# A change to a kernel

A Trainium2 kernel in raw Bass. Each change is traced through the code before it is run; then its result is given, and at the end why.

## The inputs

From the reference program:

~~~python
kernel_name = 'mk_seq_preln_d1_jaxref_r4_826e3a'
_drawn_inputs = setup_inputs
def setup_inputs(seed: int=0):
    np.random.seed(seed)
    _w = jnp.asarray
    def _L0_attn_setup():
        import jax, jax.numpy as jnp
        import numpy as np
        import math
        B, N, E, D = (4, 2048, 256, 64)
        key = jax.random.key(seed)
        kx, kq, kk, kv, ko = jax.random.split(key, 5)
        x = jax.random.normal(kx, (B, N, E), dtype=jnp.float32)
        wq = jnp.sign(jax.random.normal(kq, (D, E), dtype=jnp.float32)) / math.sqrt(E)
        wk = jnp.sign(jax.random.normal(kk, (D, E), dtype=jnp.float32)) / math.sqrt(E)
        wv = jnp.sign(jax.random.normal(kv, (D, E), dtype=jnp.float32)) / math.sqrt(E)
        wo = jnp.sign(jax.random.normal(ko, (E, D), dtype=jnp.float32)) / math.sqrt(D)
        return {'x': x, 'wq': wq, 'wk': wk, 'wv': wv, 'wo': wo}
    _L0_attn_in = _L0_attn_setup()
    def _L0_ffn_setup():
        import jax, jax.numpy as jnp
        import numpy as np
        import math
        BETA = 0.9
        THRESHOLD = 1.0
        NUM_STEPS = 5
        ALPHA = 2.0
        @jax.custom_vjp
        def spike_fn(u):
            return (u > 0).astype(u.dtype)
        def _spike_fwd(u):
            return (spike_fn(u), u)
        def _spike_bwd(u, g):
            s = jnp.pi / 2.0 * ALPHA * u
            return (g * (ALPHA / 2.0) / (1.0 + s * s),)
        spike_fn.defvjp(_spike_fwd, _spike_bwd)
        key = jax.random.key(seed)
        k1, k2, k3 = jax.random.split(key, 3)
        n_embd = 256
        x = jax.random.normal(k1, (4, 512, n_embd), dtype=jnp.float32)
        W_fc = jax.random.normal(k2, (4 * n_embd, n_embd), dtype=jnp.float32) / math.sqrt(n_embd)
        W_proj = jax.random.normal(k3, (n_embd, 4 * n_embd), dtype=jnp.float32) / math.sqrt(4 * n_embd)
        return {'x': x, 'W_fc': W_fc, 'W_proj': W_proj}
    _L0_ffn_in = _L0_ffn_setup()
    _d = {'L0_attn_x': _L0_attn_in['x'], 'L0_attn_wq': _L0_attn_in['wq'], 'L0_attn_wk': _L0_attn_in['wk'], 'L0_attn_wv': _L0_attn_in['wv'], 'L0_attn_wo': _L0_attn_in['wo'], 'L0_ffn_W_fc': _L0_ffn_in['W_fc'], 'L0_ffn_W_proj': _L0_ffn_in['W_proj']}
    _x0 = _d['L0_attn_x']
    _d['L0_attn_x'] = jax.random.normal(jax.random.fold_in(jax.random.key(seed), 1), (8, 1024, 256), dtype=_x0.dtype)
    del _x0
    return _d
def setup_inputs(seed=0):
    import zlib
    import numpy as np
    out = dict(_drawn_inputs(seed))
    spreads = {}
    factors = {}
    for name, (base, spread) in spreads.items():
        noise = np.random.default_rng([zlib.crc32(name.encode()), seed]).standard_normal(out[name].shape)
        drawn = base * np.exp(spread * noise) if base else spread * noise
        out[name] = jnp.asarray(drawn.astype(out[name].dtype))
    for name, factor in factors.items():
        out[name] = (out[name] * factor).astype(out[name].dtype)
    return out
~~~

## The kernel

This version passes the check below. Parts that the changes do not touch are left out, as marked.

~~~python
import concourse.bass as bass
from concourse import mybir
from contextlib import ExitStack
import math
import numpy as np
BATCHES, SEQ, EMB, HEAD, HID = 8, 1024, 256, 64, 1024
P = 128
GROUP = 512
TILES = GROUP // P
GROUPS = BATCHES * SEQ // GROUP
PER_BATCH = SEQ // GROUP
EC = EMB // P
FC = HID // P
GE = TILES * EMB
RING = 4
EPS = 1e-5
ATT_SCALE = math.sqrt(3.0 / HEAD)
BETA, THRESHOLD, NUM_STEPS = 0.9, 1.0, 5
UNROLL = 4
# ... lines 20 to 30 left out
        low, high = (int(np.float32(v).view(np.int32)) for v in (0.01, 4.0))
# ... lines 32 to 39 left out
def build(nc, x, w_kv, w_qq, w_o, w_up, w_down, out):
    f32, f32r = mybir.dt.float32, mybir.dt.float32r
    ACT, ALU = mybir.ActivationFunctionType, mybir.AluOpType
    THETA = spike_thresholds()
    x_d = x.rearrange("(g p t) e -> g p (t e)", p=P, t=TILES)
    x_blocks = x.rearrange("(g b q t) (k i e) -> g i k q t b e", b=4, q=32, t=TILES, k=EC, i=4)
    out_d = out.rearrange("(g p t) e -> g p (t e)", p=P, t=TILES)
    with ExitStack() as ctx:
        def sb(name, shape, dt=f32):
            return ctx.enter_context(nc.sbuf_tensor(name, shape, dt))
        def bank(name):
            return ctx.enter_context(nc.psum_tensor(name, [P, 512], f32))
        def sem(name):
            return ctx.enter_context(nc.semaphore(name))
# ... lines 54 to 58 left out
        wup_h, wup_l = (sb(f"wup_{s}", [P, EC, HID], f32r) for s in "hl")
        wdn_h, wdn_l = (sb(f"wdn_{s}", [P, FC, EMB], f32r) for s in "hl")
        ident = sb("ident", [P, P])
# ... lines 62 to 68 stand in the diff
        kvT = sb("kvT", [P, GROUP])
        kv_scaled = sb("kv_scaled", [P, GROUP])
        x_block = sb("x_block", [P, EC * GROUP])
        kv = sb("kv", [P, TILES, 2, 2, HEAD], f32r)
# ... lines 73 to 76 left out
        hid = sb("hid", [P, 4, GROUP])
        hid_h, hid_l = (sb(f"hid_{s}", [P, 2, FC, GROUP], f32r) for s in "hl")
        wup_raw = hid[:, :, :].rearrange("p s n -> p (s n)")
# ... lines 80 to 90 stand in the diff
        work_ps = [bank(f"work_ps{n}") for n in range(2)]
        kv_ps = bank("kv_ps")
# ... lines 93 to 95 left out
        def turn_banks(n):
            return (work_ps, hid_ps, y_ps)[n]
# ... lines 98 to 106 stand in the diff
            return {1: y_ps[0]}.get(n, kv_ps) if isinstance(r, int) else kv_ps
        last_banks = work_ps + hid_ps
        first_pair_loaded = sem("first_pair_loaded")
        x_block_loaded = sem("x_block_loaded")
        x_turn, first_x_turn = sem("x_turn"), sem("first_x_turn")
        x_loaded = [sem(f"x_loaded{n}") for n in range(RING)]
        x1_free = [sem(f"x1_free{n}") for n in range(RING)]
        w_loaded = {n: sem(f"w_loaded_{n}") for n in ("kv", "qq", "o", "up", "down")}
        ident_zero, ident_ready, half_ready = sem("ident_zero"), sem("ident_ready"), sem("half_ready")
        averager_ready, mean_done = sem("averager_ready"), sem("mean_done")
# ... lines 117 to 129 stand in the diff
        kv_turned, kv_in_scale, kv_high, kv_ready = sem("kv_turned"), sem("kv_in_scale"), sem("kv_high"), sem("kv_ready")
        q_done, q_high, q_rest, q_ready = sem("q_done"), sem("q_high"), sem("q_rest"), sem("q_ready")
        energy_done, energy_out, energy_ready = sem("energy_done"), sem("energy_out"), sem("energy_ready")
        eo_done, eo_high, eo_ready = sem("eo_done"), sem("eo_high"), sem("eo_ready")
        att_done, x1_ready = sem("att_done"), sem("x1_ready")
        up_done, relu_done, hid_done = sem("up_done"), sem("relu_done"), sem("hid_done")
        hid_high, hid_ready = sem("hid_high"), sem("hid_ready")
        y_done, count_step, out_ready = sem("y_done"), sem("count_step"), sem("out_ready")
        last_y_done, last_step = sem("last_y_done"), sem("last_step")
        y_free = sem("y_free")
        def counted(r, first, per_round):
            assert first > 0 or isinstance(r, int), first
            return r * per_round + first
        def upto(r, n, per=1, plus=0):
            return counted(r, per * n + plus, per * UNROLL)
# ... lines 145 to 148 left out
        BLOCK_LOADS = 16 * 4 * EC
        BY_MATMUL = 3
# ... lines 151 to 153 left out
        def there(r, n):
            return not isinstance(r, int) or 0 <= n < GROUPS
        def is_first(r, i):
            return isinstance(r, int) and i == 0
        def is_last(r, n):
            return isinstance(r, int) and n == GROUPS - 1
        def lane(r, n, which):
            return 1 if isinstance(r, int) and n == 1 else which
        def closes_batch(n):
            return n % PER_BATCH == PER_BATCH - 1
        block = ctx.enter_context(nc.Block())
        @block.sync
        def _(sp):
            def load(r, n):
# ... lines 168 to 181 stand in the diff
            def store_last(first, end):
                sp.wait_ge(last_step, end * (NUM_STEPS + 1))
# ... lines 184 to 195 stand in the diff
                sp.dma_start(xs[:, 0, cols], x_d[0, :, cols]).then_inc(loaded, 16)
            sp.dma_start(wqq_raw[:, :], w_qq).then_inc(w_loaded["qq"], 16)
            load(0, 1)
            sp.dma_start(wup_raw, w_up).then_inc(w_loaded["up"], 16)
            sp.dma_start(wdn_raw, w_down).then_inc(w_loaded["down"], 16)
# ... lines 201 to 208 stand in the diff
            store_last(3, 4)
            for n, s in enumerate(x1_free):
                sp.wait_ge(s, 16 * (GROUPS // RING + 1 + 2 * (n == (GROUPS - 1) % RING)))
        @block.gpsimd
        def _(pool):
# ... lines 214 to 229 stand in the diff
                nc.gpsimd.tensor_tensor(low[:, chunks, :], raw.rearrange("p (k n) -> p k n", k=low.shape[1])[:, chunks, :],
                                        high[:, chunks, :].bitcast(f32), ALU.subtract).then_inc(ready, 1)
# ... lines 232 to 237 left out
            def low_half(r, i, c):
                pool.wait_ge(hid_high, upto(r, i, FC, c + 1))
                nc.gpsimd.tensor_tensor(hid_l[:, i % 2, c, :], hid[:, c % 4, :], hid_h[:, i % 2, c, :].bitcast(f32),
                                        ALU.subtract).then_inc(hid_ready, 1)
# ... lines 242 to 263 stand in the diff
            def high_half_of_weights(centred, raw, high, out_high):
                act.wait_ge(centred, 1)
                nc.scalar.activation(high[:, :, :], raw, ACT.Copy).then_inc(out_high, 1)
            def half_of_columns(loaded, raw, high, out_high, h):
                act.wait_ge(loaded, 16)
                chunks = slice(h * high.shape[1] // 2, (h + 1) * high.shape[1] // 2)
                nc.scalar.activation(high[:, chunks, :], raw.rearrange("p (k n) -> p k n", k=high.shape[1])[:, chunks, :],
                                     ACT.Copy).then_inc(out_high, 1)
            def rectify(r, i, c):
                act.wait_ge(up_done, upto(r, i, FC, c + 1))
                if there(r, i - 1) or c > 1:
                    act.wait_ge(hid_done, upto(r, i, FC, c - 1))
# ... lines 276 to 281 stand in the diff
            def high_half(r, i, c):
                act.wait_ge(hid_done, upto(r, i, FC, c + 1))
                nc.scalar.activation(hid_h[:, i % 2, c, :], hid[:, c % 4, :], ACT.Copy).then_inc(hid_high, 1)
            def kvT_out(r, n):
                act.wait_ge(kvT_done, upto(r, n + 1))
                if there(r, n - 1):
                    act.wait_ge(kv_turned, upto(r, n))
                nc.scalar.activation(kvT[:, :], kv_bank(r, n)[:, :], ACT.Copy).then_inc(kvT_ready, 1)
            def kv_high_half(r, n):
                act.wait_ge(kv_in_scale, upto(r, n + 1))
                if there(r, n - 1):
                    act.wait_ge(energy_done, upto(r, n))
                src = kv_scaled[:, :].rearrange("p (a d) -> p a d", d=HEAD)
                dst = kv[:, :, :, 0, :].rearrange("p t s d -> p (t s) d")
                nc.scalar.activation(dst, src, ACT.Copy).then_inc(kv_high, 1)
# ... lines 297 to 301 left out
            def energy_first_half(r, n):
                act.wait_ge(energy_done, upto(r, n + 1))
                if there(r, n - PER_BATCH):
                    act.wait_ge(energy_ready, upto_batches(r, n - 1))
                nc.scalar.activation(energy_half[:, :], e_ps[:, 0:HEAD], ACT.Copy, scale=ATT_SCALE)\
                    .then_inc(energy_out, 1)
            def eo_high_half(r, n):
                act.wait_ge(eo_done, upto_batches(r, n + 1))
                if there(r, n - 2):
                    act.wait_ge(att_done, upto(r, n - 1))
                nc.scalar.activation(eo_h[:, :], e_ps[:, 0:EMB], ACT.Copy).then_inc(eo_high, 1)
            def xT_high_half(r, n):
# ... lines 314 to 317 left out
                if there(r, n - 2):
                    act.wait_ge(q_done, upto(r, n - 1))
# ... lines 320 to 330 stand in the diff
                    if c:
                        high_half(0, 0, c - 1)
# ... lines 333 to 336 left out
                    if c == 2:
                        kvT_out(0, 2)
                    if c == 3:
# ... lines 340 to 348 stand in the diff
                if is_first(r, i):
                    first_step()
                    return
                for c in range(FC):
# ... lines 353 to 355 left out
                            high_half(r, i, c - 1)
                        square(r, i, c)
# ... lines 358 to 394 stand in the diff
        def _(dve):
            def as_f32(half):
                return half.bitcast(f32)
# ... lines 398 to 400 left out
            def low_half_of_weights(out_high, raw, high, low, ready):
                dve.wait_ge(out_high, 1)
                nc.vector.tensor_tensor(low[:, :, :], raw.rearrange("p (k n) -> p k n", k=low.shape[1]),
                                        as_f32(high[:, :, :]), ALU.subtract).then_inc(ready, 1)
            def centre_weights(loaded, raw, first, centred):
                dve.wait_ge(loaded, 16)
                dve.wait_ge(mean_done, first + 1)
                w = raw.rearrange("p (k n) -> p k n", k=EC)
                mean = (y_ps[0], e_ps)[first][:, 0:2 * HEAD].unsqueeze(1).broadcast_to([P, EC, 2 * HEAD])
# ... lines 410 to 416 stand in the diff
                    dve.wait_ge(q_ready, 3 if isinstance(r, int) and n == 2 else upto(r, n))
                by_token = rstd1[:, n % RING, :].unsqueeze(2).broadcast_to([P, TILES, 2 * HEAD])
                nc.vector.tensor_tensor(kv_scaled[:, :].rearrange("p (t d) -> p t d", t=TILES),
                                        kv_bank(r, n)[:, :].rearrange("p (t d) -> p t d", t=TILES),
                                        by_token, ALU.mult).then_inc(kv_in_scale, 1)
            def kv_low_half(r, n):
                dve.wait_ge(kv_high, upto(r, n + 1))
                src = kv_scaled[:, :].rearrange("p (a d) -> p a d", d=HEAD)
# ... lines 425 to 463 stand in the diff
                for t in range(TILES):
                    cols = slice(t * EMB, (t + 1) * EMB)
                    att = work_ps[t // 2][:, (t % 2) * EMB:(t % 2 + 1) * EMB]
                    last = nc.vector.scalar_tensor_tensor(x1[:, n % RING, cols], att, rstd1[:, n % RING, t:t + 1],
                                                          xs[:, n % RING, cols], ALU.mult, ALU.add)
                last.then_inc(x1_ready, 1)
                dve.wait_ge(x1_ready, upto(r, n + 1))
            def xT_low_half(r, n):
                for k in range(EC):
                    dve.wait_ge(xT_high, upto(r, n, EC, k + 1))
                    last = nc.vector.tensor_tensor(xT_l[:, n % 2, k, :], x_turned(r, n, k),
                                                   as_f32(xT_h[:, n % 2, k, :]), ALU.subtract)
                last.then_inc(xT_ready, 1)
# ... lines 477 to 489 stand in the diff
                if there(r, n - 1):
# ... lines 491 to 507 left out
                    .then_inc(eo_ready, 1)
# ... lines 509 to 520 stand in the diff
                    if 2 <= o < PAIR_OPS - 1:
                        dve.wait_ge(count_step, upto(r, n, 2 * COUNTED, pair * COUNTED + o - 1))
# ... lines 523 to 531 stand in the diff
                                                       x1[:, n % RING, cols], ALU.mult, ALU.add)\
                            .then_inc(out_ready if o == PAIR_OPS - 1 else count_step, 1)
            def last_spikes(t):
                cols = slice(t * EMB, (t + 1) * EMB)
                acc, mine = cnt[:, t // 2, t % 2, :], x1[:, (GROUPS - 1) % RING, cols]
# ... lines 537 to 546 stand in the diff
                    .then_inc(last_step, 1)
            def first_moments(r, n):
                if isinstance(r, int) and n == 0:
# ... lines 550 to 569 stand in the diff
                if is_first(r, i):
                    first_step()
                    return
# ... lines 573 to 579 stand in the diff
                    energy_sum(r, i + 2)
                if there(r, i - 2):
# ... lines 582 to 607 stand in the diff
            low_half_of_weights(wkv_high, wkv_raw[:, :], wkv_h, wkv_l, wkv_ready)
            xT_low_half(0, 0)
            dve.wait_ge(wq_high, 1)
            nc.vector.tensor_tensor(wq_hl[:, :, 1, :], wqq_raw.rearrange("p (k s n) -> p k s n", k=EC, s=2)[:, :, 0, :], as_f32(wq_hl[:, :, 0, :]),
                                    ALU.subtract).then_inc(wq_ready, 1)
# ... lines 613 to 628 stand in the diff
        def _(pe):
            mm = nc.tensor.matmul
# ... lines 631 to 635 left out
            def keep_warm(rounds, idle=y_ps[1]):
                with pe.Fori(0, rounds) as _:
                    for _ in range(UNROLL):
                        nc.tensor.transpose(idle[:, 0:P], ident[:, :], ident[:, :])
# ... lines 640 to 651 left out
            def average_weights(loaded, raw, first):
                pe.wait_ge(loaded, 16)
                for k in range(EC):
# ... lines 655 to 669 stand in the diff
                    pe.wait_ge(kv_ready, upto(r, n))
# ... lines 671 to 682 left out
            def project_q(r, n):
                if isinstance(r, int) and n < 3:
# ... lines 685 to 691 stand in the diff
                    mm(q_bank(r, n)[0:HEAD, :], wq_hl[:, k, 0, :], xT_l[:, n % 2, k, :], start=False, stop=False)
                last = mm(q_bank(r, n)[:, :], both[1], xT_h[:, n % 2, 1, :], start=False, stop=True)
# ... lines 694 to 710 left out
            def attend(r, n):
                pe.wait_ge(eo_ready, upto_batches(r, n + PER_BATCH))
                pe.wait_ge(q_ready, upto(r, n + 2 if there(r, n + 1) and not (isinstance(r, int) and n == 1) else n + 1))
                for t in range(TILES):
# ... lines 715 to 717 left out
                    last = mm(dst, q, eo_l[:, :], start=False, stop=True)
                last.then_inc(att_done, 1)
# ... lines 720 to 727 stand in the diff
                    cols = slice(c * P, (c + 1) * P)
                    last = three(hid_ps[c % 2][:, :], (wup_h[:, k, cols], wup_l[:, k, cols]),
# ... lines 730 to 756 left out
            def first_step():
                for c in range(FC):
# ... lines 759 to 765 left out
                    if c == 3:
# ... lines 767 to 776 stand in the diff
                if is_first(r, i):
# ... lines 778 to 787 left out
                for c in range(FC):
                    if there(r, i):
                        project_up(r, i, c)
                    if there(r, i - 1):
# ... lines 792 to 808 stand in the diff
            average_weights(w_loaded["kv"], wkv_raw, 0)
# ... lines 810 to 813 left out
            project_kv(0, 0)
# ... lines 815 to 831 stand in the diff
    from concourse.bass_utils import run_bass_kernel_spmd
    def chunks(w):
        rows, n = w.shape
# ... lines 835 to 852 left out
~~~

## The check

Each version is built for the chip and then run in the instruction-level simulator with its race detector on. The run must end, and the outputs must be finite and agree with the reference within bounds. A version can fail by a data race, a semaphore race, a deadlock, NaN or inf, wrong values, a read of memory that it has not written, or a refusal by the build. The simulator fills memory that was never written with NaN and refuses most reads of bytes that still belong to an earlier tile. The race detector takes semaphore waits and drains, with what follows from them, as order. Queue order serves between TensorE's matmuls and transposes, except in the row-tile case below; on another engine it does not order a compute instruction's write after an earlier compute instruction's read, whatever the distance. It also counts as data races, when nothing orders them, two engines on one PSUM bank and 32-partition quadrant, reads included; two matmuls from different row tiles of one tiling mode into one bank and quadrant; and two Pool instructions in which different Q7 cores both read or both write the same 16 partitions, the cores being counted from each operand's start partition. A wait on an engine's compute instruction covers its earlier compute instructions. Most reads of SBUF or PSUM bytes last written under another tensor's name are refused, padding included.

## Change 1, to the kernel above

~~~diff
--- before.py
+++ after.py
@@ -62,7 +62,7 @@
         averager = sb("averager", [P, P])
         xs = sb("xs", [P, RING, GE])
         x1 = sb("x1", [P, RING, GE])
-        x2n = sb("x2n", [P, GE])
+        turned = sb("turned", [P, GE])
         xT_h, xT_l = (sb(f"xT_{s}", [P, 2, EC, GROUP], f32r) for s in "hl")
         x2T_h, x2T_l = (sb(f"x2T_{s}", [P, 2, EC, GROUP], f32r) for s in "hl")
         qT = sb("qT", [P, 2, GROUP], f32r)
@@ -80,11 +80,13 @@
         wdn_raw = x1[:, 2:4, :].rearrange("p s n -> p (s n)")
         cnt = sb("cnt", [P, 2, 2, EMB])
         credit = sb("credit", [P, 1 + RING + 2])
-        stat = [sb(f"stat{n}", [P, TILES, 6]) for n in (1, 2)]
-        mv = [sb(f"mv{n}", [P, TILES, 2]) for n in (1, 2)]
-        ve = [sb(f"ve{n}", [P, TILES]) for n in (1, 2)]
+        stat = [sb(f"stat{n}", [P, TILES, 6]) for n in range(3)]
+        mv = [sb(f"mv{n}", [P, TILES, 2]) for n in range(3)]
+        ve = [sb(f"ve{n}", [P, TILES]) for n in range(2)]
+        x1_blocks = nc.dram_tensor("x1_blocks", (2, 4, 32, TILES * EC, 4, 32), f32, kind="Internal").ap()
         rstd1 = sb("rstd1", [P, RING, TILES])
-        rstd2 = sb("rstd2", [P, TILES])
+        theta = sb("theta", [P, NUM_STEPS])
+        bound = sb("bound", [P, RING, TILES, NUM_STEPS])
         neg_half = sb("neg_half", [P, TILES])
         hid_ps = [bank(f"hid_ps{n}") for n in range(2)]
         y_ps = [bank(f"y_ps{n}") for n in range(2)]
@@ -98,9 +100,13 @@
         def x_turned(r, n, k):
             if by_matmul(r, n):
                 return turn_banks(n)[k][:, :]
-            return x2n[:, k * GROUP:(k + 1) * GROUP]
-        def turn2_banks(r, n):
-            return {0: y_ps}.get(n, work_ps) if isinstance(r, int) else work_ps
+            return turned[:, k * GROUP:(k + 1) * GROUP]
+        def x1_by_matmul(n):
+            return n < 2
+        def x1_turned(n, k):
+            if x1_by_matmul(n):
+                return (y_ps, work_ps)[n][k][:, :].rearrange("p (t n) -> p t n", t=TILES)
+            return turned[:, :].rearrange("p (t k n) -> p k t n", t=TILES, k=EC)[:, k, :, :]
         def q_bank(r, n):
             return {0: work_ps[1], 2: y_ps[1]}.get(n, work_ps[0]) if isinstance(r, int) else work_ps[0]
         def kv_bank(r, n):
@@ -117,13 +123,16 @@
         wkv_centred, wq_centred = sem("wkv_centred"), sem("wq_centred")
         wkv_high, wkv_ready = sem("wkv_high"), sem("wkv_ready")
         wq_high, wq_ready = sem("wq_high"), sem("wq_ready")
+        wup_mean, wup_centred = sem("wup_mean"), sem("wup_centred")
         wup_high, wup_ready = sem("wup_high"), sem("wup_ready")
         wdn_high, wdn_ready = sem("wdn_high"), sem("wdn_ready")
         stats_done = [sem(f"stats{n}_done") for n in (1, 2)]
-        moments_ready = [sem(f"moments{n}_ready") for n in (1, 2)]
+        moments_ready = sem("moments_ready")
         aggregated = [sem(f"moments{n}_aggregated") for n in (1, 2)]
-        rstd_ready = [sem(f"rstd{n}_ready") for n in (1, 2)]
-        x2n_ready, x2n_turned = sem("x2n_ready"), sem("x2n_turned")
+        rstd_ready = sem("rstd_ready")
+        theta_ready, bound_ready = sem("theta_ready"), sem("bound_ready")
+        x1_turn, first_x1_turn = sem("x1_turn"), sem("first_x1_turn")
+        x1_blocks_written, x1_blocks_back = sem("x1_blocks_written"), sem("x1_blocks_back")
         xT_high, xT_ready = sem("xT_high"), sem("xT_ready")
         x2T_high, x2T_ready = sem("x2T_high"), sem("x2T_ready")
         kvT_done, kvT_ready = sem("kvT_done"), sem("kvT_ready")
@@ -168,14 +177,29 @@
                 if there(r, n - RING):
                     sp.wait_ge(x1_ready, upto(r, n - RING + 1))
                 sp.dma_start(xs[:, n % RING, :], x_d[r * UNROLL + n, :, :]).then_inc(x_loaded[n % RING], 16)
-            def load_blocks(r, n):
-                if not isinstance(r, int) or n > BY_MATMUL:
-                    sp.wait_ge(x_turn, upto(r, n - BY_MATMUL))
+            def load_blocks(n):
+                if n > BY_MATMUL:
+                    sp.wait_ge(x_turn, n - BY_MATMUL)
+                if not x1_by_matmul(n - 3):
+                    sp.wait_ge(x1_turn, n - 4)
                 for i in range(4):
                     for k in range(EC):
                         dst = x_block[32 * i:32 * (i + 1), k * GROUP:(k + 1) * GROUP]
-                        sp.dma_start(dst.rearrange("q (t b e) -> q t b e", t=TILES, b=4), x_blocks[r * UNROLL + n, i, k])\
+                        sp.dma_start(dst.rearrange("q (t b e) -> q t b e", t=TILES, b=4), x_blocks[n, i, k])\
                             .then_inc(x_block_loaded, 16)
+            def scatter_x1(n):
+                sp.wait_ge(x1_ready, n + 1)
+                if n >= 4:
+                    sp.wait_ge(x1_blocks_back, 16 * (n - 3))
+                for b in range(4):
+                    src = x1[32 * b:32 * (b + 1), n % RING, :].rearrange("q (s i e) -> q s i e", s=TILES * EC, i=4)
+                    sp.dma_start(x1_blocks[n % 2, :, :, :, b, :].rearrange("i q s e -> q s i e"), src)\
+                        .then_inc(x1_blocks_written, 16)
+            def gather_x1(n):
+                sp.wait_ge(x1_blocks_written, 64 * (n - 1))
+                sp.wait_ge(x_turn, min(n, GROUPS - BY_MATMUL))
+                sp.dma_start(x_block[:, :], x1_blocks[n % 2].rearrange("i q s b e -> (i q) (s b e)"))\
+                    .then_inc(x1_blocks_back, 16)
             def store(r, n):
                 sp.wait_ge(out_ready, upto(r, n + 1, 2))
                 sp.dma_start(out_d[r * UNROLL + n, :, :], x1[:, n % RING, :]).then_inc(x1_free[n % RING], 16)
@@ -184,12 +208,15 @@
                 n, cols = GROUPS - 1, slice(first * EMB, end * EMB)
                 sp.dma_start(out_d[n, :, cols], x1[:, n % RING, cols]).then_inc(x1_free[n % RING], 16)
             def step(r, i):
-                if there(r, i + RING) and not (isinstance(r, int) and i < 0):
-                    load_blocks(r, i + RING)
+                if there(r, i - 2):
+                    store(r, i - 2)
+                if there(r, i + 1) and not x1_by_matmul(i + 1):
+                    scatter_x1(i + 1)
+                    gather_x1(i + 1)
                 if there(r, i + RING + 1):
                     load(r, i + RING + 1)
-                if there(r, i - 1):
-                    store(r, i - 1)
+                if there(r, i + RING) and i >= 0:
+                    load_blocks(i + RING)
             sp.dma_start(wkv_raw[:, :], w_kv).then_inc(w_loaded["kv"], 16)
             for pair, loaded in enumerate((first_pair_loaded, x_loaded[0])):
                 cols = slice(pair * GE // 2, (pair + 1) * GE // 2)
@@ -201,8 +228,8 @@
             sp.dma_start(wo2[:, :], w_o).then_inc(w_loaded["o"], 16)
             load(0, 2)
             load(0, 3)
-            load_blocks(0, 3)
-            for i in range(-1, GROUPS):
+            load_blocks(3)
+            for i in range(-1, GROUPS + 1):
                 step(0, i)
             store_last(0, 2)
             store_last(2, 3)
@@ -214,16 +241,27 @@
             nc.gpsimd.memset(ident[:, :], 0.0).then_inc(ident_zero, 1)
             nc.gpsimd.memset(averager[:, :], 1.0 / EMB).then_inc(averager_ready, 1)
             nc.gpsimd.memset(neg_half[:, :], -0.5).then_inc(half_ready, 1)
+            for level in range(NUM_STEPS):
+                nc.gpsimd.memset(theta[:, level:level + 1], THETA[level]).then_inc(theta_ready, 1)
             pool.wait_ge(ident_zero, 1)
             nc.gpsimd.affine_select(out=ident[:, :], in_=ident[:, :], compare_op=ALU.not_equal, fill=1.0, base=0,
                                     pattern=[[-1, P]], channel_multiplier=1).then_inc(ident_ready, 1)
             pool.wait_ge(half_ready, 1)
-            def inverse_deviation(r, n, which):
-                pool.wait_ge(moments_ready[which], upto(r, n + 1))
-                b = lane(r, n, which)
-                power = rstd2[:, :] if which else rstd1[:, n % RING, :]
-                nc.gpsimd.tensor_tensor(power, ve[b][:, :], neg_half[:, :], ALU.pow)\
-                    .then_inc(rstd_ready[which], 1)
+            def inverse_deviation(r, n):
+                pool.wait_ge(moments_ready, upto(r, n + 1))
+                nc.gpsimd.tensor_tensor(rstd1[:, n % RING, :], ve[n % 2][:, :], neg_half[:, :], ALU.pow)\
+                    .then_inc(rstd_ready, 1)
+            def low_half_of_up(h):
+                pool.wait_ge(wup_high, h + 1)
+                cols = slice(h * HID // 2, (h + 1) * HID // 2)
+                nc.gpsimd.tensor_tensor(wup_l[:, :, cols], wup_raw.rearrange("p (k n) -> p k n", k=EC)[:, :, cols],
+                                        wup_h[:, :, cols].bitcast(f32), ALU.subtract).then_inc(wup_ready, 1)
+            def kv_low_half(r, n):
+                pool.wait_ge(kv_high, upto(r, n + 1))
+                src = kv_scaled[:, :].rearrange("p (a d) -> p a d", d=HEAD)
+                high = kv[:, :, :, 0, :].rearrange("p t s d -> p (t s) d")
+                low = kv[:, :, :, 1, :].rearrange("p t s d -> p (t s) d")
+                nc.gpsimd.tensor_tensor(low, src, high.bitcast(f32), ALU.subtract).then_inc(kv_ready, 1)
             def low_half_of_weights(out_high, raw, high, low, ready, h):
                 pool.wait_ge(out_high, h + 1)
                 chunks = slice(h * high.shape[1] // 2, (h + 1) * high.shape[1] // 2)
@@ -242,22 +280,21 @@
             def step(r, i):
                 for c in range(FC):
                     if c == (1 if is_first(r, i) else 4) and there(r, i + 3):
-                        inverse_deviation(r, 2 if is_first(r, i) else i + 3, 0)
-                    if c == 4 and there(r, i + 1):
-                        inverse_deviation(r, i + 1, 1)
+                        inverse_deviation(r, 2 if is_first(r, i) else i + 3)
+                    if c == 7 and there(r, i + 3) and not is_first(r, i):
+                        kv_low_half(r, i + 3)
                     if c == 2 and there(r, i + 3) and not is_first(r, i):
                         x_low_half(r, i + 3)
                     if there(r, i):
                         low_half(r, i, c)
                 if is_first(r, i):
-                    inverse_deviation(r, 3, 0)
-            inverse_deviation(0, 0, 0)
-            inverse_deviation(0, 1, 0)
-            low_half_of_weights(wup_high, wup_raw, wup_h, wup_l, wup_ready, 0)
-            low_half_of_weights(wup_high, wup_raw, wup_h, wup_l, wup_ready, 1)
+                    inverse_deviation(r, 3)
+            inverse_deviation(0, 0)
+            inverse_deviation(0, 1)
+            low_half_of_up(0)
+            low_half_of_up(1)
             low_half_of_weights(wdn_high, wdn_raw, wdn_h, wdn_l, wdn_ready, 0)
             low_half_of_weights(wdn_high, wdn_raw, wdn_h, wdn_l, wdn_ready, 1)
-            inverse_deviation(0, 0, 1)
             steps(pool, step)
         @block.scalar
         def _(act):
@@ -276,6 +313,8 @@
                 nc.scalar.activation(relu[:, c % 2, :], hid_ps[c % 2][:, :], ACT.Relu).then_inc(relu_done, 1)
             def square(r, i, c):
                 act.wait_ge(relu_done, upto(r, i, FC, c + 1))
+                if i == 0 and c == 1:
+                    act.wait_ge(wup_ready, 2)
                 if there(r, i - 1) or c > 3:
                     act.wait_ge(hid_ready, upto(r, i, FC, c - 3))
                 nc.scalar.activation(hid[:, c % 4, :], relu[:, c % 2, :], ACT.Square).then_inc(hid_done, 1)
@@ -320,11 +359,20 @@
                 for k in range(EC):
                     nc.scalar.activation(xT_h[:, n % 2, k, :], x_turned(r, n, k), ACT.Copy).then_inc(xT_high, 1)
             def x2T_high_half(r, n):
-                act.wait_ge(x2n_turned, upto(r, n + 1))
+                if x1_by_matmul(n):
+                    act.wait_ge(first_x1_turn, n + 1)
+                else:
+                    act.wait_ge(x1_turn, n - 1)
                 if there(r, n - 2):
                     act.wait_ge(up_done, upto(r, n - 1, FC))
                 for k in range(EC):
-                    nc.scalar.activation(x2T_h[:, n % 2, k, :], turn2_banks(r, n)[k][:, :], ACT.Copy).then_inc(x2T_high, 1)
+                    nc.scalar.activation(x2T_h[:, n % 2, k, :].rearrange("p (t n) -> p t n", t=TILES), x1_turned(n, k), ACT.Copy)\
+                        .then_inc(x2T_high, 1)
+            def high_half_of_up(h):
+                act.wait_ge(wup_centred, 2 * h + 2)
+                cols = slice(h * HID // 2, (h + 1) * HID // 2)
+                nc.scalar.activation(wup_h[:, :, cols], wup_raw.rearrange("p (k n) -> p k n", k=EC)[:, :, cols], ACT.Copy)\
+                    .then_inc(wup_high, 1)
             def first_step():
                 for c in range(FC):
                     rectify(0, 0, c)
@@ -340,9 +388,10 @@
                         q_high_half(0, 2)
                     if c == 4:
                         kv_high_half(0, 2)
+                    if c == 5:
+                        x2T_high_half(0, 1)
                     if c == 6:
                         kvT_out(0, 3)
-                        x2T_high_half(0, 1)
                 high_half(0, 0, FC - 1)
                 kv_high_half(0, 3)
             def step(r, i):
@@ -358,37 +407,37 @@
                     if c == 0 and there(r, i + 2):
                         q_high_half(r, i + 2)
                     if there(r, i + 2) and closes_batch(i + 2):
+                        if c == 0:
+                            energy_first_half(r, i + 2)
                         if c == 1:
-                            energy_first_half(r, i + 2)
-                        if c == 2:
                             eo_high_half(r, i + 2)
                     if c == 1 and there(r, i + 3):
                         xT_high_half(r, i + 3)
+                    if c == 4 and there(r, i + 3):
+                        kvT_out(r, i + 3)
                     if c == 6 and there(r, i + 3):
-                        kvT_out(r, i + 3)
+                        kv_high_half(r, i + 3)
                     if c == 6 and there(r, i + 1):
                         x2T_high_half(r, i + 1)
                 if there(r, i):
                     high_half(r, i, FC - 1)
-                if there(r, i + 3):
-                    kv_high_half(r, i + 3)
             high_half_of_weights(wkv_centred, wkv_raw[:, :], wkv_h, wkv_high)
             act.wait_ge(wq_centred, 1)
             nc.scalar.activation(wq_hl[:, :, 0, :], wqq_raw.rearrange("p (k s n) -> p k s n", k=EC, s=2)[:, :, 0, :], ACT.Copy).then_inc(wq_high, 1)
             xT_high_half(0, 0)
             xT_high_half(0, 1)
-            half_of_columns(w_loaded["up"], wup_raw, wup_h, wup_high, 0)
             kvT_out(0, 0)
+            kv_high_half(0, 0)
             q_high_half(0, 0)
-            half_of_columns(w_loaded["up"], wup_raw, wup_h, wup_high, 1)
             kvT_out(0, 1)
-            kv_high_half(0, 0)
+            high_half_of_up(0)
+            kv_high_half(0, 1)
             q_high_half(0, 1)
-            kv_high_half(0, 1)
+            energy_first_half(0, PER_BATCH - 1)
             half_of_columns(w_loaded["down"], wdn_raw, wdn_h, wdn_high, 0)
-            energy_first_half(0, PER_BATCH - 1)
+            eo_high_half(0, PER_BATCH - 1)
+            high_half_of_up(1)
             half_of_columns(w_loaded["down"], wdn_raw, wdn_h, wdn_high, 1)
-            eo_high_half(0, PER_BATCH - 1)
             x2T_high_half(0, 0)
             steps(act, step)
         @block.vector
@@ -410,7 +459,7 @@
                 nc.vector.tensor_tensor(w, w, mean, ALU.subtract).then_inc(centred, 1)
             def kv_scale(r, n):
                 dve.wait_ge(kv_turned, upto(r, n + 1))
-                dve.wait_ge(rstd_ready[0], upto(r, n + 1))
+                dve.wait_ge(rstd_ready, upto(r, n + 1))
                 if there(r, n - 1):
                     dve.wait_ge(kv_ready, upto(r, n))
                 if not isinstance(r, int) or n >= 2:
@@ -425,39 +474,44 @@
                 high = kv[:, :, :, 0, :].rearrange("p t s d -> p (t s) d")
                 low = kv[:, :, :, 1, :].rearrange("p t s d -> p (t s) d")
                 nc.vector.tensor_tensor(low, src, as_f32(high), ALU.subtract).then_inc(kv_ready, 1)
-            def moments(r, n, which):
-                b = lane(r, n, which)
-                if there(r, n - 1) and b == which:
-                    dve.wait_ge(rstd_ready[which], upto(r, n))
-                    if which:
-                        dve.wait_ge(x2n_ready, upto(r, n, 2))
-                if isinstance(r, int) and which == 1 and n == 0:
-                    dve.wait_ge(rstd_ready[0], 2)
+            def centre_up(h, k):
+                dve.wait_ge(wup_mean, h + 1)
+                rows = wup_raw.rearrange("p (k n) -> p k n", k=EC)[:, k, h * HID // 2:(h + 1) * HID // 2]
+                nc.vector.tensor_tensor(rows, rows, hid_ps[h][:, :], ALU.subtract).then_inc(wup_centred, 1)
+            def moments(n, which):
+                if which:
+                    b = 2
+                    if n:
+                        dve.wait_ge(bound_ready, n)
+                else:
+                    b = n % 2
+                    if n >= 2:
+                        dve.wait_ge(rstd_ready, n - 1)
                 for t in range(TILES):
-                    if t == TILES // 2 and isinstance(r, int) and n == 0 and which == 0:
+                    if t == TILES // 2 and n == 0 and which == 0:
                         dve.wait_ge(x_loaded[0], 16)
                     last = nc.vector.bn_stats(stat[b][:, t, :], (xs, x1)[which][:, n % RING, t * EMB:(t + 1) * EMB])
                 last.then_inc(stats_done[which], 1)
-                dve.wait_ge(stats_done[which], upto(r, n + 1))
+                dve.wait_ge(stats_done[which], n + 1)
                 nc.vector.memset(credit[:, 1 + RING + which:2 + RING + which], 0.0)
                 for t in range(TILES):
                     last = nc.vector.bn_aggr(mv[b][:, t, :], stat[b][:, t, :])
                 last.then_inc(aggregated[which], 1)
-                dve.wait_ge(aggregated[which], upto(r, n + 1))
-                nc.vector.tensor_scalar(ve[b][:, :], mv[b][:, :, 1], EPS, None, ALU.add)\
-                    .then_inc(moments_ready[which], 1)
-            def normalise(r, n):
-                dve.wait_ge(rstd_ready[1], upto(r, n + 1))
-                if there(r, n - 1):
-                    dve.wait_ge(x2n_turned, upto(r, n))
-                    if there(r, n + 2):
-                        dve.wait_ge(xT_ready, upto(r, n + 3))
-                for t in range(TILES):
-                    cols = slice(t * EMB, (t + 1) * EMB)
-                    last = nc.vector.tensor_scalar(x2n[:, cols], x1[:, n % RING, cols], mv[1][:, t, 0:1],
-                                                   rstd2[:, t:t + 1], ALU.subtract, ALU.mult)
-                    if t % 2:
-                        last.then_inc(x2n_ready, 1)
+                dve.wait_ge(aggregated[which], n + 1)
+                if which:
+                    if n == 0:
+                        dve.wait_ge(theta_ready, NUM_STEPS)
+                    nc.vector.scalar_tensor_tensor(
+                        bound[:, n % RING, :, :], mv[b][:, :, 1:2].broadcast_to([P, TILES, NUM_STEPS]), EPS,
+                        theta[:, :].unsqueeze(1).broadcast_to([P, TILES, NUM_STEPS]), ALU.add, ALU.mult).then_inc(bound_ready, 1)
+                else:
+                    nc.vector.tensor_scalar(ve[b][:, :], mv[b][:, :, 1], EPS, None, ALU.add).then_inc(moments_ready, 1)
+            def turn_x1(n):
+                dve.wait_ge(x1_blocks_back, 16 * (n - 1))
+                dve.wait_ge(xT_ready, min(n + 3, GROUPS))
+                if n >= GROUPS - 2:
+                    dve.wait_ge(x2T_ready, n)
+                nc.vector.transpose(turned[:, :], x_block[:, :]).then_inc(x1_turn, 1)
             def residual(r, n):
                 dve.wait_ge(att_done, upto(r, n + 1))
                 dve.wait_ge(x1_free[n % RING], upto_slot(r, n))
@@ -477,13 +531,16 @@
             def x2T_low_half(r, n):
                 for k in range(EC):
                     dve.wait_ge(x2T_high, upto(r, n, EC, k + 1))
-                    last = nc.vector.tensor_tensor(x2T_l[:, n % 2, k, :], turn2_banks(r, n)[k][:, :],
-                                                   as_f32(x2T_h[:, n % 2, k, :]), ALU.subtract)
+                    low, high = (half[:, n % 2, k, :].rearrange("p (t n) -> p t n", t=TILES) for half in (x2T_l, x2T_h))
+                    last = nc.vector.tensor_tensor(low, x1_turned(n, k), as_f32(high), ALU.subtract)
                 last.then_inc(x2T_ready, 1)
-            def turn_blocks(r, n):
-                dve.wait_ge(x_block_loaded, counted(r, BLOCK_LOADS * (n - BY_MATMUL + 1), BLOCK_LOADS * UNROLL))
-                dve.wait_ge(x2n_turned, upto(r, n - 2))
-                nc.vector.transpose(x2n[:, :], x_block[:, :]).then_inc(x_turn, 1)
+            def turn_blocks(n):
+                dve.wait_ge(x_block_loaded, BLOCK_LOADS * (n - BY_MATMUL + 1))
+                if n > BY_MATMUL:
+                    dve.wait_ge(xT_ready, n)
+                if n >= 5:
+                    dve.wait_ge(x2T_ready, n - 2)
+                nc.vector.transpose(turned[:, :], x_block[:, :]).then_inc(x_turn, 1)
             def q_low_half(r, n):
                 dve.wait_ge(q_high, upto(r, n + 1))
                 dve.wait_ge(kv_ready, 2 if isinstance(r, int) and n < 3 else upto(r, n + 1))
@@ -509,12 +566,15 @@
             PAIR_OPS = 2 * (NUM_STEPS + 1)
             COUNTED = PAIR_OPS - 2
             def spikes(r, n, pair, ops):
+                def limit(level):
+                    return bound[:, n % RING, 2 * pair + a, level:level + 1]
                 for o in ops:
                     level, a = o // 2, o % 2
                     y = y_ps[pair][:, a * EMB:(a + 1) * EMB]
                     acc = cnt[:, pair, a, :]
                     cols = slice((2 * pair + a) * EMB, (2 * pair + a + 1) * EMB)
                     if o == 0:
+                        dve.wait_ge(bound_ready, n + 1)
                         dve.wait_ge(y_done, upto(r, n, 2, pair + 1))
                         if pair:
                             dve.wait_ge(out_ready, upto(r, n, 2, 1))
@@ -523,9 +583,9 @@
                     if o == PAIR_OPS - 1:
                         dve.wait_ge(y_free, upto(r, n, 2, pair + 3))
                     if level == 0:
-                        nc.vector.tensor_scalar(acc, y, THETA[0], None, ALU.is_gt).then_inc(count_step, 1)
+                        nc.vector.tensor_scalar(acc, y, limit(0), None, ALU.is_gt).then_inc(count_step, 1)
                     elif level < NUM_STEPS:
-                        nc.vector.scalar_tensor_tensor(acc, y, THETA[level], acc, ALU.is_gt, ALU.add)\
+                        nc.vector.scalar_tensor_tensor(acc, y, limit(level), acc, ALU.is_gt, ALU.add)\
                             .then_inc(y_free if o == PAIR_OPS - 3 else count_step, 1)
                     else:
                         nc.vector.scalar_tensor_tensor(x1[:, n % RING, cols], acc, 1.0 / NUM_STEPS,
@@ -537,10 +597,12 @@
                 y = last_banks[t][:, 0:EMB]
                 dve.wait_ge(last_y_done, t + 1)
                 dve.wait_ge(out_ready, 2 * (GROUPS - 1))
-                nc.vector.tensor_scalar(acc, y, THETA[0], None, ALU.is_gt).then_inc(last_step, 1)
+                limit = [bound[:, (GROUPS - 1) % RING, t, level:level + 1] for level in range(NUM_STEPS)]
+                dve.wait_ge(bound_ready, GROUPS)
+                nc.vector.tensor_scalar(acc, y, limit[0], None, ALU.is_gt).then_inc(last_step, 1)
                 for level in range(1, NUM_STEPS):
                     dve.wait_ge(last_step, t * (NUM_STEPS + 1) + level)
-                    nc.vector.scalar_tensor_tensor(acc, y, THETA[level], acc, ALU.is_gt, ALU.add)\
+                    nc.vector.scalar_tensor_tensor(acc, y, limit[level], acc, ALU.is_gt, ALU.add)\
                         .then_inc(last_step, 1)
                 dve.wait_ge(last_step, t * (NUM_STEPS + 1) + NUM_STEPS)
                 nc.vector.scalar_tensor_tensor(mine, acc, 1.0 / NUM_STEPS, mine, ALU.mult, ALU.add)\
@@ -550,20 +612,19 @@
                     dve.wait_ge(first_pair_loaded, 16)
                 else:
                     dve.wait_ge(x_loaded[n % RING], upto_slot(r, n))
-                moments(r, n, 0)
+                moments(n, 0)
             def first_step():
-                turn_blocks(0, 3)
+                turn_blocks(3)
                 xT_low_half(0, 2)
                 first_moments(0, 2)
                 xT_low_half(0, 3)
                 residual(0, 1)
-                moments(0, 1, 1)
                 q_low_half(0, 2)
                 kv_scale(0, 2)
                 kv_low_half(0, 2)
-                normalise(0, 1)
                 x2T_low_half(0, 1)
                 first_moments(0, 3)
+                moments(0, 1)
                 kv_scale(0, 3)
                 kv_low_half(0, 3)
             def step(r, i):
@@ -573,7 +634,7 @@
                 if there(r, i - 2):
                     spikes(r, i - 2, 1, range(0, PAIR_OPS // 2))
                 if there(r, i + 3):
-                    turn_blocks(r, i + 3)
+                    turn_blocks(i + 3)
                 if there(r, i + 2):
                     q_low_half(r, i + 2)
                 if there(r, i + 2) and closes_batch(i + 2):
@@ -582,26 +643,26 @@
                     spikes(r, i - 2, 1, range(PAIR_OPS // 2, PAIR_OPS))
                 if there(r, i + 2) and closes_batch(i + 2):
                     eo_low_half(r, i + 2)
+                if there(r, i + 1):
+                    residual(r, i + 1)
                 if there(r, i + 3):
                     first_moments(r, i + 3)
-                if there(r, i + 1):
-                    residual(r, i + 1)
-                    moments(r, i + 1, 1)
+                if there(r, i):
+                    moments(i, 1)
                 if is_last(r, i - 1):
                     for t in range(TILES):
                         last_spikes(t)
                     return
                 if there(r, i - 1):
                     spikes(r, i - 1, 0, range(0, PAIR_OPS // 2))
-                if there(r, i + 1):
-                    normalise(r, i + 1)
+                if there(r, i + 3):
+                    kv_scale(r, i + 3)
+                if there(r, i + 1) and not x1_by_matmul(i + 1):
+                    turn_x1(i + 1)
                 if there(r, i - 1):
                     spikes(r, i - 1, 0, range(PAIR_OPS // 2, PAIR_OPS))
                 if there(r, i + 1):
                     x2T_low_half(r, i + 1)
-                if there(r, i + 3):
-                    kv_scale(r, i + 3)
-                    kv_low_half(r, i + 3)
             centre_weights(w_loaded["kv"], wkv_raw[:, :], 0, wkv_centred)
             centre_weights(w_loaded["qq"], wqq_raw[:, :], 1, wq_centred)
             first_moments(0, 0)
@@ -613,16 +674,18 @@
             xT_low_half(0, 1)
             first_moments(0, 1)
             kv_scale(0, 0)
+            centre_up(0, 0)
             kv_low_half(0, 0)
             kv_scale(0, 1)
+            centre_up(0, 1)
             kv_low_half(0, 1)
             q_low_half(0, 0)
             energy_sum(0, PER_BATCH - 1)
             q_low_half(0, 1)
             eo_low_half(0, PER_BATCH - 1)
+            centre_up(1, 0)
+            centre_up(1, 1)
             residual(0, 0)
-            moments(0, 0, 1)
-            normalise(0, 0)
             x2T_low_half(0, 0)
             steps(dve, step)
         @block.tensor
@@ -655,15 +718,22 @@
                     last = mm((y_ps[0], e_ps)[first][:, 0:2 * HEAD], averager[:, :], raw[:, k * 2 * HEAD:(k + 1) * 2 * HEAD],
                               start=(k == 0), stop=(k == EC - 1))
                 last.then_inc(mean_done, 1)
-            def turn_second(r, n):
+            def turn_x1(n):
+                pe.wait_ge(x1_ready, n + 1)
                 for t in range(TILES):
-                    if t % 2 == 0:
-                        pe.wait_ge(x2n_ready, upto(r, n, 2, t // 2 + 1))
                     for k in range(EC):
                         at = t * EMB + k * P
-                        last = nc.tensor.transpose(turn2_banks(r, n)[k][:, t * P:(t + 1) * P], x2n[:, at:at + P],
+                        last = nc.tensor.transpose((y_ps, work_ps)[n][k][:, t * P:(t + 1) * P], x1[:, n % RING, at:at + P],
                                                    ident[:, :])
-                last.then_inc(x2n_turned, 1)
+                last.then_inc(first_x1_turn, 1)
+            def average_up(h):
+                pe.wait_ge(w_loaded["up"], 16)
+                pe.wait_ge(xT_ready, 2)
+                rows = wup_raw.rearrange("p (k n) -> p k n", k=EC)
+                for k in range(EC):
+                    last = mm(hid_ps[h][:, :], averager[:, :], rows[:, k, h * HID // 2:(h + 1) * HID // 2],
+                              start=(k == 0), stop=(k == EC - 1))
+                last.then_inc(wup_mean, 1)
             def project_kv(r, n):
                 pe.wait_ge(xT_ready, upto(r, n + 1))
                 if there(r, n - 2):
@@ -685,7 +755,9 @@
                     pe.wait_ge(xT_ready, n + 1)
                     pe.wait_ge(wq_ready, 1)
                 else:
-                    pe.wait_ge(x2T_ready, upto(r, n - 1))
+                    pe.wait_ge(x1_ready, n - 1)
+                    if n == 3:
+                        pe.wait_ge(x2T_ready, 2)
                 both = [wq_hl[:, k, :, :].rearrange("p s d -> p (s d)") for k in range(EC)]
                 mm(q_bank(r, n)[:, :], both[0], xT_h[:, n % 2, 0, :], start=True, stop=False)
                 for k in range(EC):
@@ -720,8 +792,8 @@
             def project_up(r, i, c):
                 if c == 0:
                     pe.wait_ge(x2T_ready, upto(r, i + 1))
-                    if isinstance(r, int) and i == 0:
-                        pe.wait_ge(wup_ready, 2)
+                if c % (FC // 2) == 0 and i == 0:
+                    pe.wait_ge(wup_ready, 1 + 2 * c // FC)
                 if there(r, i - 1) or c > 1:
                     pe.wait_ge(relu_done, upto(r, i, FC, c - 1))
                 for k in range(EC):
@@ -767,10 +839,10 @@
                         project_q(0, 2)
                     if c == 4:
                         turn_kv(0, 2)
+                        turn_x1(1)
                     if c == 6:
                         energy_sum(0, 2)
                         project_kv(0, 3)
-                        turn_second(0, 1)
                     if c == 7:
                         turn_kv(0, 3)
             def step(r, i):
@@ -792,17 +864,14 @@
                         project_down(r, i - 1, c)
                     if c == 0 and there(r, i + 2):
                         project_q(r, i + 2)
-                    if c == 1 and there(r, i + 2):
                         energy_sum(r, i + 2)
-                    if c == 2 and there(r, i + 2) and closes_batch(i + 2):
+                    if c == 1 and there(r, i + 2) and closes_batch(i + 2):
                         energy_times_wo(r, i + 2)
-                    if c == 3 and there(r, i + 1):
+                    if c == 2 and there(r, i + 1):
                         attend(r, i + 1)
-                    if c == 6 and there(r, i + 3):
+                    if c == 4 and there(r, i + 3):
                         project_kv(r, i + 3)
-                    if c == 6 and there(r, i + 1):
-                        turn_second(r, i + 1)
-                    if c == 7 and there(r, i + 3):
+                    if c == 5 and there(r, i + 3):
                         turn_kv(r, i + 3)
             keep_warm(4)
             pe.wait_ge(averager_ready, 1)
@@ -815,17 +884,18 @@
             project_q(0, 0)
             turn_kv(0, 0)
             project_kv(0, 1)
+            average_up(0)
             project_q(0, 1)
             turn_kv(0, 1)
             energy_sum(0, 0)
             energy_sum(0, 1)
             keep_warm(2)
             energy_times_wo(0, PER_BATCH - 1)
-            keep_warm(2)
+            average_up(1)
             attend(0, 0)
-            keep_warm(12)
-            turn_second(0, 0)
-            keep_warm(4, work_ps[1])
+            keep_warm(4)
+            turn_x1(0)
+            keep_warm(3, work_ps[1])
             steps(pe, step)
 def kernel(L0_attn_x, L0_attn_wq, L0_attn_wk, L0_attn_wv, L0_attn_wo, L0_ffn_W_fc, L0_ffn_W_proj):
     import concourse.bacc as bacc
~~~

### Trace

1. Hunks in order.
- `x2n` becomes `turned`.
- `stat`, `mv` grow to three; `rstd2` goes; new `x1_blocks` (DRAM), `theta`, `bound`.
- `x_turned` reads `turned`; new `x1_by_matmul` (n < 2), `x1_turned` (`y_ps`, `work_ps` or `turned`).
- Semaphores: `wup_mean`, `wup_centred`, single `moments_ready`, `rstd_ready`, `theta_ready`, `bound_ready`, `x1_turn`, `first_x1_turn`, `x1_blocks_written`, `x1_blocks_back`.
- SP: `load_blocks` waits, `scatter_x1`, `gather_x1` (into `x_block`), store moved to i-2, loop to `GROUPS + 1`.
- Pool: `theta` memsets, `inverse_deviation` on `ve[n % 2]`, `low_half_of_up`, `kv_low_half`, step order.
- ACT: `square` wait, `x2T_high_half`, `high_half_of_up`, reorders.
- DVE: `centre_up` (`hid_ps[h]`), `moments`, `turn_x1`, `turn_blocks`, `limit` from `bound`, reorders.
- PE: `turn_x1`, `average_up`, waits in `project_q` and `project_up`, reorders.

2. The in-place centring of `wup_raw`, which is `hid` seen as [P, 2048]. As `k n`: k=0 is columns 0..1023, k=1 is 1024..2047. `hid[:,0]` = (k0,h0), `hid[:,1]` = (k0,h1), `hid[:,2]` = (k1,h0), `hid[:,3]` = (k1,h1). `average_up(h)` reads half h after `w_loaded["up"]`; `centre_up(h,k)` waits `wup_mean >= h+1` and writes only half h. `wup_centred` reaches 2 after (0,0),(0,1) and 4 after (1,1), which `high_half_of_up` waits for as `2*h+2`. Halves are disjoint, so PE's read of h=1 meets no write of h=0.

3. Does `square` overwrite `hid` before Pool has read it? `square(0,0,0)` writes (k0,h0): it follows `relu_done` 1, `up_done` 1, and `project_up` c=0 waits `wup_ready >= 1`. c=1 writes (k0,h1) and has the new `act.wait_ge(wup_ready, 2)`; c=2, 3 stand behind it. Closed.

4. `hid_ps` banks. `turn_banks(1)` is `hid_ps`; `average_up` waits `xT_ready >= 2`, raised by `xT_low_half(0,1)` after `xT_high` and its own PSUM reads. `project_up(0,0,0)` writes `hid_ps[0]` after `wup_ready` 1, which follows `wup_centred` 2. c=1 writes `hid_ps[1]`, read by `centre_up(1,*)`: c=0 waited `x2T_ready >= 1`, a DVE increment later than `centre_up(1,1)`, and a wait on an instruction covers the earlier ones. Ordered.

5. PE `turn_x1(0)` writes `y_ps` after `x1_ready` 1, which covers the DVE reads of `y_ps[0]` in `centre_weights` and `kv_scale(0,1)`; `kvT_out(0,1)` precedes `kv_turned`. In `first_step`, `project_q(0,2)` writes `y_ps[1]` after `project_up` c=0 waited `x2T_ready` 1. `turn_x1(1)` writes `work_ps` after `x1_ready >= 2`, i.e. `residual(0,1)`. Turning 3 is by DVE; turning 2 goes to `y_ps` in lines left out.

6. `project_q(n)` writes `work_ps[0]`, and the wait becomes `x1_ready >= n-1`. In PE step i it runs n=i+2; the last attend was attend(i) = attend(n-2), and `x1_ready >= n-1` is residual(n-2). For n=3 `x2T_ready >= 2` covers the readers of `turn_x1(1)`. Its read of `xT[n%2]` is covered by `project_kv(n)` of the step before, with `xT_ready >= n+1`; for n=3 that is `project_kv(0,3)`. `attend(i+1)` writes `work_ps` after `q_ready >= i+3`, and `q_low_half(i+2)` follows residual(i) on DVE. Closed.

7. `x_block` now has two writers. SP step i: `gather_x1(i+1)`, then `load_blocks(i+4)`. `gather_x1(n)` waits `x_turn >= min(n,13)`; `x_turn` = m-2 after `turn_blocks(m)`, so n means block n+2, the last loaded (step n-2). For n=2: `x_turn` 2 = turn_blocks(4), loaded in step 0. But step 1 issues gather(2) before `load_blocks(5)`, which waits `x1_turn >= 1` = DVE `turn_x1(2)`. Correct: `load_blocks(n)` waits `x1_turn >= n-4` = turn_x1(n-3). Gather(n) against turn_x1(n-1): `load_blocks(n+2)` stood earlier on SP with `x1_turn >= n-2` = turn_x1(n-1), for n+2 <= 15. For n=14, 15 no such load exists. Does gather(14) overwrite before turn_x1(13) reads? `scatter_x1(14)` waits `x1_ready >= 15`, residual(14) in DVE step 13, after turn_x1(13) in step 12. Likewise for 15. The line closes it.

8. DMA semaphores. `x1_blocks_written`: four DMAs per scatter, wait `64*(n-1)` is the full total (n=2: 64), and the next scatter is issued behind that wait on SP. `x1_blocks_back`: gather(n) makes 16(n-1). Can gather(n+1) be in flight while DVE waits for 16(n-1)? It needs `x1_ready >= n+2`, raised after turn_x1(n). The Trainium skill, "DMA: Bandwidth & Descriptors", warns of two DMAs in flight on one semaphore; that case does not arise. `scatter_x1(4)` reuses slot 0 after `x1_blocks_back >= 16` = gather(2). `x_block_loaded`: next load waits `x_turn`.

9. Does `spikes(n)` write `x1` in place before scatter(n) has read it? Scatter(n) completes before gather(n), which DVE `turn_x1(n)` waits for in step n-1; the spike write comes in step n+1 or later. For n<2, `x2T_low_half` chains to `first_x1_turn`.

10. `turned`. DVE `turn_x1(n)` waits `xT_ready >= n+3`, the low half of block n+2, turned in step n-1; that low half follows `xT_high` (Pool's `x_low_half` is left out). `turn_blocks(n)` waits `x2T_ready >= n-2` = x2T_low_half(n-3): n=5 gives 3, made at the end of step 1. For n=14, 15 `x2T_ready >= n` covers the previous x1 readers; for 3 <= n <= 13 `turn_blocks(n+2)` between them waited `x2T_ready >= n`. Every count is reached.

11. Layout. Partition of `x_block` = (i,q), free = (s,b,e), holding x1[32b+q, s*128+32i+e]. The 32×32 block transpose gives partition (i,e), free (s,b,q), with s = t*2+k, matching `"p (t k n) -> p k t n"` and token n = 32b+q. Values are right.

12. Arithmetic. Centred weights remove the mean: W·(x−μ) = (W − mean_e W)·x. relu² and the projection scale y by var+eps, so y_norm > θ becomes y > θ(var+eps), which is `bound`. Exact in form; only threshold ties differ.

13. `moments`. `which=1` runs n=0 in `first_step`, n=i in step i; `stats_done[1]` counts n+1. `bound_ready >= n` protects `mv[2]`. `bound[n%4]` was last read by spikes(n-4) in step n-2; later same-engine waits (`stats_done`) cover it. `which=0`: `rstd_ready >= n-1` frees `ve[n%2]`. `mv[b]`: covered since rstd follows `moments_ready`. `rstd1[n%4]` rewritten for n=i+3, last read by residual(i-1), earlier than `moments_ready`. The pointer scalar `limit` is fp32 SBUF beside one PSUM tensor input, which is legal.

14. `kv_low_half` on Pool for n>=4: `kv_ready` 1..4 come from DVE, 5 from Pool after `kv_high` 5, which needs `kv_scale(4)` after `kv_ready >= 4`. Increments are ordered. Its write of `kv` follows `energy_done` through `kv_high_half`. All operands start at partition 0 on SBUF.

15. Cycles. Step i: DVE residual(i+1) needs attend (PE c=2), which needs `q_ready` i+3, earlier on DVE. `kv_scale(i+3)` needs PE c=5 and Pool c=4 after `first_moments`. `turn_x1(i+1)` needs SP: store(i-2) waits `out_ready` from the same DVE step, earlier. ACT c=6 `x2T_high_half` waits `x1_turn`, which needs only Pool c=2. First step: PE `turn_x1(1)` at c=4 needs residual(1), fed by left-out lines; ACT c=5 follows. Prologue: residual(0) waits `x1_free`, left out; `high_half_of_up(1)` needs `average_up(1)`, issued before attend(0). SP stores 0..14 in steps 2..16; `x1` slot of residual(i+1) is freed by store(i-3). No cycle shows.

16. Weighing. No fault follows from the printed lines. The riskiest new access is the gather into the shared `x_block` for n=14, 15, closed by `sp.wait_ge(x1_ready, n + 1)` in `scatter_x1`. Residual risk lies in left-out waits and in threshold ties. The forecast is a pass.

Verdict before the run: it passes the check (chance of passing: 66 in 100).

### Result

The version passed the check. It also gave the right result on a Trainium2 chip.

## Why change 1 passed

A near version failed with a data race:

~~~text
RaceCondition: Single-core race (core 0)
WRITE(hid) without proper synchronization with prior op READ(hid) which is Pool instruction #18, but this WRITE is only synchronized with Pool instructions through #17.
Prior Instruction I-399 :  PL TensorTensor wait:S[wup_high]>=2 out=[dt.float32r@wup_l_set+512:[[2048, 128], [1024, 2], [1, 512]]] in=[dt.float32@hid_set+512:[[2048, 128], [1024, 2], [1, 512]], dt.float32@wup_h_set+512:[[2048, 128], [1024, 2], [1, 512]]] op=AluOpType.subtract  update:S[wup_ready]++1
[cut]
~~~

From that version to this one:

~~~diff
--- before.py
+++ after.py
@@ -314,4 +314,6 @@
             def square(r, i, c):
                 act.wait_ge(relu_done, upto(r, i, FC, c + 1))
+                if i == 0 and c == 1:
+                    act.wait_ge(wup_ready, 2)
                 if there(r, i - 1) or c > 3:
                     act.wait_ge(hid_ready, upto(r, i, FC, c - 3))
~~~

The tightest place is the weight staging in `hid`. `wup_raw` is `hid` seen as 2048 columns, and the change splits W_up by column halves of 512, so h=1 is `hid[:,1]` and `hid[:,3]`. Pool's `low_half_of_up(1)` reads those slots while ScalarE's `square` reuses them as activation scratch.

Before the change, `project_up` waited `wup_ready >= 2` at c=0, which covered both Pool reads through `up_done` and `relu_done`. Now it waits `1 + 2 * c // FC`: 1 at c=0, and 2 only at c=4. So `square(0,0,1)` and `square(0,0,3)` lose that cover.

The near version shows this. The prior instruction I-399 waits `wup_high>=2` and reads `hid_set+512` with pattern `[1024, 2], [1, 512]`, which is h=1. It is Pool instruction #18, while the write is ordered only through #17, likely the h=0 half. The message is cut before the writer; it is likely `square` at c=1.

The added `act.wait_ge(wup_ready, 2)` at `i == 0 and c == 1` closes it, and c=3 stands behind that wait on the same queue. The rule comes from the check's description and the message: a write after another engine's read needs a semaphore wait that reaches that read.

The trace in hindsight. The forecast was right, and step 3 decided it: with the slot map of step 2 it named `act.wait_ge(wup_ready, 2)` as the guard of (k0,h1), the line whose absence raced. Step 16 ranked the gather into `x_block` as riskiest and left that wait out. Step 15 is false in "needs only Pool c=2": DVE `turn_x1` also waits `x1_blocks_back >= 16*(n-1)`, and for n=14, 15 `x2T_ready >= n`. Step 6 is false at the last group: `attend` for n=15 waits `q_ready >= 16`, not i+3, and that count is raised before residual(14); the cover there is `x2T_ready >= 15` in `project_up` at c=0. Step 10 omits that the `xT_ready` wait is capped at `GROUPS`. Steps 5, 10 and 15 rested on left-out lines (turning 2, `x_low_half`, the `x1_free` credits). The pass settles those waits and the threshold ties for the test's inputs.

To carry over. When a wait for a staged buffer is relaxed from "all parts done" to one part at a time, and that buffer aliases a scratch buffer, map each part to the scratch slots. Then check that the first writer of each slot waits for the last reader of that part.
